# Pre-norm causal ALiBi attention plus top-1 routed experts

A Trainium2 kernel in raw Bass, and a series of changes to it. Each change is traced through the code, then its result is given.

The kernel projects and routes the tokens, runs attention over eight groups of four heads, multiplies routed rows by expert weights and combines the results. In `attend`, each group has 40 rounds of one query chunk and one key block. The tensor engine first scores queries against keys into `max_ps`, masked on the diagonal, for the row maxima, then scores keys against queries into `score_ps`; the scalar engine takes the exponentials into four `probs` slots, and the tensor engine accumulates `y_ps` and `den_ps`. Gpsimd adds pairs of off-diagonal rounds into `pair_sum`, the vector engine takes the maxima and the inverses, and the sync queue moves data. Explicit semaphore counts such as `scored`, `exp_done`, `pv_done` and `accs_left` order the engines.

## The inputs

The reference program's inputs, by name, type and shape:

~~~text
L0_attn_x: float32 [2, 2048, 512]
L0_attn_W_qkv: float32 [512, 1536]
L0_attn_W_o: float32 [512, 512]
L0_ffn_wg: float32 [512, 8]
L0_ffn_W: float32 [8, 512, 512]
L0_ffn_b: float32 [8, 512]
~~~

## The kernel

This version passes the check below. Parts that the changes do not touch are left out, as marked.

~~~python
from contextlib import ExitStack
import numpy as np
import concourse.bass as bass
from concourse import mybir
from concourse.alu_op_type import AluOpType as ALU
F32 = mybir.dt.float32
F32R = mybir.dt.float32r
BF16 = mybir.dt.bfloat16
I32 = mybir.dt.int32
ACT = mybir.ActivationFunctionType
AX = mybir.AxisListType
P = 128
B, S, D = 2, 2048, 512
H, DH = 16, 32
E = 8
N = B * S
CH = 512
NCH = N // CH
TPC = CH // P
NT = N // P
KC = D // P
HG = P // DH
G = B * H // HG
GB = H // HG
QT = S // P
QC = S // CH
SLOT_TILES = NT + E - 1
SLOTS = (SLOT_TILES + 1) * P
Y_BUFS = 2
EPS = 1e-5
NEG = -1e30
SCALE = float(np.float32(1.0) / np.sqrt(np.float32(DH)))
SLOPES = [float(np.float32(2.0) ** (np.float32(-8.0) / np.float32(i))) for i in range(1, H + 1)]
ROW_ALIBI = 3 * DH
ROW_MAX = ROW_ALIBI + 2
ROWS = ROW_MAX + 2
ROUNDS = [(c, jb) for c in range(QC) for jb in range(TPC * (c + 1))]
NR = len(ROUNDS)
MAX_UNITS = [(i, kc, hh) for i in range(QT) for kc in range(i // TPC + 1) for hh in range(HG)]
NMU = len(MAX_UNITS)
NSU = NR * HG
S_BANKS, M_BANKS, P_SLOTS = 3, 3, 4
PAIR_OF = {}
for _r, (_c, _jb) in enumerate(ROUNDS):
    if _jb < TPC * _c:
        PAIR_OF[_r] = len(PAIR_OF) // 2
NPAIR = len(PAIR_OF) // 2
PAIR_LAST = {p: r for r, p in PAIR_OF.items()}
LAST_ROUND = [max(r for r, (cc, _) in enumerate(ROUNDS) if cc == c) for c in range(QC)]
UNIT, FOLD, TURN, SPLIT = "unit", "fold", "turn", "split"
OF_CHUNK = [[u for u, (i, _, _) in enumerate(MAX_UNITS) if i // TPC == c] for c in range(QC)]
def spread(events, rounds):
    n = len(rounds)
    return {r: events[len(events) * k // n:len(events) * (k + 1) // n] for k, r in enumerate(rounds)}
def units_of(dg, *chunks):
    return [(dg, UNIT, u) for c in chunks for u in OF_CHUNK[c]]
def plan(parts, chains):
    out = [[] for _ in range(NR)]
    for part in parts:
        for r, events in part.items():
            out[r] += events
    for dg, c, r in chains:
        out[r] = [(dg, FOLD, c), *out[r], (dg, TURN, c)]
        out[r + 1] = [(dg, SPLIT, c), *out[r + 1]]
    return out
AHEAD = 9
RATE = NMU // NR
STREAM = units_of(1, *range(QC))
EARLY = STREAM[:RATE * (NR - AHEAD)]
LATE = [(0, UNIT, u) for _, _, u in STREAM[RATE * (NR - AHEAD):]]
PLAN_MID = plan([spread(LATE, range(0, AHEAD)), spread(EARLY, range(AHEAD, NR))],
                [(0, 3, AHEAD), (1, 0, AHEAD + 4), (1, 1, AHEAD + 12), (1, 2, AHEAD + 24)])
PLAN_LAST = plan([spread(LATE, range(0, AHEAD))], [(0, 3, AHEAD)])
PLAN_BEFORE = [units_of(0, 0) + [(0, FOLD, 0)] + units_of(0, 1)[:8] + [(0, TURN, 0), (0, SPLIT, 0)] + units_of(0, 1)[8:]]
PLAN_FIRST = plan([spread(units_of(0, 2), range(0, 9)), spread(units_of(0, 3), range(9, 20)),
                   spread(EARLY, range(20, NR))],
                  [(0, 1, 0), (0, 2, 9), (0, 3, 20), (1, 0, 23), (1, 1, 28), (1, 2, 36)])
def max_banks(this, before, ahead):
    mine = [e for events in this for e in events if e[1] in (UNIT, TURN)]
    theirs = [e for events in before for e in events if e[1] in (UNIT, TURN)]
    out = {}
    for k, e in enumerate(mine):
        bank = (len(mine) - 1 - k) % M_BANKS
        last = None
        if k >= M_BANKS:
            last = mine[k - M_BANKS]
# ... lines 87 to 89 left out
        out[e] = bank, last
    return out
BANKS_BEFORE = max_banks(PLAN_BEFORE, [], 0)
BANKS_FIRST = max_banks(PLAN_FIRST, PLAN_BEFORE, 0)
BANKS_MID = max_banks(PLAN_MID, PLAN_MID, 1)
BANKS_LAST = max_banks(PLAN_LAST, PLAN_MID, 1)
def plan_of(g, last):
    if last:
        return PLAN_LAST, BANKS_LAST
    if isinstance(g, int) and g == 0:
        return PLAN_FIRST, BANKS_FIRST
    return PLAN_MID, BANKS_MID
LEAVE_AT = {(LAST_ROUND[c] + 1) % NR: ((LAST_ROUND[c] + 1) // NR, c) for c in range(QC)}
QUARTERS = 4
INVERT_AT = {(LAST_ROUND[c] + 2 + k) % NR: ((LAST_ROUND[c] + 2 + k) // NR, c, k)
             for c in range(QC) for k in range(QUARTERS)}
Y_BEFORE_PAIR = {min([p for p in range(NPAIR) if PAIR_LAST[p] > (LAST_ROUND[c] + 2 + QUARTERS) % NR] or [NPAIR]):
                 ((LAST_ROUND[c] + 2 + QUARTERS) // NR, c) for c in range(QC)}
class Memory:
    pass
def wait_past(eng, sem, count):
    if not isinstance(count, int) or count > 0:
        eng.wait_ge(sem, count)
def earlier_user(u, ring, per_group):
    if u >= ring:
        return 0, u - ring
    return 1, max(v for v in range(per_group) if v % ring == u % ring)
def prenorm_alibi_attention_plus_top1_experts(nc, x, w_qkv, w_o, w_g, w_e, b_e, out):
    m = Memory()
    m.x, m.out = x.rearrange("b s d -> (b s) d"), out.rearrange("b s d -> (b s) d")
    m.w_qkv, m.w_o, m.w_g, m.w_e, m.b_e = w_qkv, w_o, w_g, w_e, b_e
    m.q_hi_d = nc.dram_tensor("q_hi_d", [G, P, S], F32).ap()
    m.q_lo_d = nc.dram_tensor("q_lo_d", [G, P, S], F32).ap()
    m.k_hi_d = nc.dram_tensor("k_hi_d", [G, P, S], F32).ap()
    m.k_lo_d = nc.dram_tensor("k_lo_d", [G, P, S], F32).ap()
    m.v_d = nc.dram_tensor("v_d", [N, D], F32).ap()
    m.xn_d = nc.dram_tensor("xn_d", [N, D], F32).ap()
    m.y_d = nc.dram_tensor("y_d", [G, P, S], F32).ap()
    m.slot_x_d = nc.dram_tensor("slot_x_d", [SLOTS, D], F32).ap()
    m.slot_y_d = nc.dram_tensor("slot_y_d", [SLOT_TILES * P, D], F32).ap()
    m.k_rows_d = nc.dram_tensor("k_rows_d", [4, H, S], F32).ap()
    m.q_rows_d = nc.dram_tensor("q_rows_d", [6, HG, S], F32).ap()
    with ExitStack() as held:
        def sb(name, shape, dt):
            return held.enter_context(nc.sbuf_tensor(name, shape, dt))
        m.ident = sb("ident", [P, P], F32)
        m.ident_bf = sb("ident_bf", [P, P], BF16)
        m.mask_qk = sb("mask_qk", [P, P], BF16)
        m.mask_kq = sb("mask_kq", [P, P], BF16)
        m.ones = sb("ones", [P, DH], F32)
# ... lines 140 to 145 left out
        with ExitStack() as c:
            with nc.sbuf_tensor("w_nat", [P, 2, E, KC, D], F32) as m.w_nat:
                pass
            m.q_aug = c.enter_context(nc.sbuf_tensor("q_aug", [P, 2, HG, S], F32R))
            m.k_aug = c.enter_context(nc.sbuf_tensor("k_aug", [P, 2, HG, S], F32R))
            attend(nc, m)
            right = lambda n, s, d: held.enter_context(nc.sbuf_tensor(n, s, d, side="right"))
# ... lines 153 to 157 left out
def project_and_route(nc, m):
    NQK = 2 * D // P
    NG = NQK + TPC
    BANKS = 4
    AHEAD = 6
    NV = 12
    EIGHTS = P // H
    KEYS = S // EIGHTS
    ZEROED = 2
    with ExitStack() as c:
        sb = lambda n, s, d: c.enter_context(nc.sbuf_tensor(n, s, d))
        pb = lambda n, s, d: c.enter_context(nc.psum_tensor(n, s, d))
        sem = lambda n: c.enter_context(nc.semaphore(n))
# ... lines 171 to 253 left out
        w_hi_done, w_lo_done, wg_done = sem("w_hi_done"), sem("w_lo_done"), sem("wg_done")
        blank, ident_done, cols_set, cols_loaded, filled, tables = (
            sem("blank"), sem("ident_done"), sem("cols_set"), sem("cols_loaded"), sem("filled"), sem("tables"))
        rows_stored, zeros_stored = sem("rows_stored"), sem("zeros_stored")
        made, logits_ready, shifted, exp_done, step_done, hot_ready, counted = (
            sem("made"), sem("logits_ready"), sem("shifted"), sem("exp_done"), sem("step_done"), sem("hot_ready"),
            sem("counted"))
        def chunk_pairs(eng, body):
            body(0, 0, True)
            body(0, 1, True)
            with eng.Fori(1, NCH // 2 - 1) as i:
                body(i, 0, True)
                body(i, 1, True)
            body(NCH // 2 - 1, 0, True)
            body(NCH // 2 - 1, 1, False)
        with nc.Block() as block:
            @block.sync
            def _(sp):
                x_c = m.x.rearrange("(c a p) d -> c p a d", a=TPC, p=P)
                xn_c = m.xn_d.rearrange("(c a p) d -> c p a d", a=TPC, p=P)
                v_c = m.v_d.rearrange("(n p) d -> n p d", p=P)
                sp.dma_start(xt[:, 0], x_c[0]).then_inc(x_loaded[0], 16)
                for k in range(KC):
                    sp.dma_start(w_f[:, k], m.w_qkv[k * P:(k + 1) * P, :]).then_inc(w_loaded[k], 16)
                    if k == 0:
                        sp.dma_start(wg_f[:], m.w_g.rearrange("(k p) n -> p k n", p=P)).then_inc(wg_loaded, 16)
                sp.dma_start(xt[:, 1], x_c[1]).then_inc(x_loaded[1], 16)
                def body(i, half, more):
                    ch = 2 * i + half
                    batch, cc = i // (QC // 2), (i % (QC // 2)) * 2 + half
                    sp.wait_ge(xn_done, (ch + 1) * TPC)
                    sp.dma_start(xn_c[ch], xn[:, half]).then_inc(xn_stored[half], 16)
                    if not isinstance(i, int) or i < NCH // 2 - 1:
                        sp.dma_start(xt[:, half], x_c[ch + 2]).then_inc(x_loaded[half], 16)
                    for e in range(NQK):
                        hi_d, lo_d = (m.q_hi_d, m.q_lo_d) if e < NQK // 2 else (m.k_hi_d, m.k_lo_d)
                        g = batch * GB + e % GB
                        sp.wait_ge(copied, ch * NG + e + 1)
                        sp.dma_start(hi_d[g, :, bass.ts(cc, CH)], st_hi[:, e % BANKS].bitcast(F32)).then_inc(hi_stored[e % BANKS], 16)
                        sp.wait_ge(lo_done, ch * NQK + e + 1)
                        sp.dma_start(lo_d[g, :, bass.ts(cc, CH)], st_lo[:, e % BANKS].bitcast(F32)).then_inc(lo_stored[e % BANKS], 16)
                    for a in range(TPC):
                        sp.wait_ge(copied, ch * NG + NQK + a + 1)
                        sp.dma_start(v_c[ch * TPC + a], st_v[:, a % 2]).then_inc(v_stored[a % 2], 16)
                chunk_pairs(sp, body)
                for s in (*hi_stored, *lo_stored):
                    sp.wait_ge(s, 16 * NCH * NQK // BANKS)
                for s in v_stored:
                    sp.wait_ge(s, 16 * NCH * TPC // 2)
                for s in xn_stored:
                    sp.wait_ge(s, 16 * NCH // 2)
            @block.gpsimd
            def _(pool):
                for t in (m.ident, m.ident_bf, m.mask_qk, m.mask_kq):
                    nc.gpsimd.memset(t[:], 0.0).then_inc(blank, 1)
                pool.wait_ge(blank, 4)
                for t in (m.ident, m.ident_bf):
                    nc.gpsimd.affine_select(out=t[:], in_=t[:], compare_op=ALU.not_equal, fill=1.0, base=0,
                                            pattern=[[-1, P]], channel_multiplier=1).then_inc(ident_done, 1)
                nc.gpsimd.affine_select(out=m.mask_qk[:], in_=m.mask_qk[:], compare_op=ALU.is_ge, fill=NEG, base=0,
                                        pattern=[[-1, P]], channel_multiplier=1)
                nc.gpsimd.affine_select(out=m.mask_kq[:], in_=m.mask_kq[:], compare_op=ALU.is_ge, fill=NEG, base=0,
                                        pattern=[[1, P]], channel_multiplier=-1)
                nc.gpsimd.memset(m.ones[:], 1.0)
                for h in range(H):
                    here = slice(h * EIGHTS, (h + 1) * EIGHTS)
                    nc.gpsimd.memset(cols_row[0:1, 0, here], SLOPES[h]).then_inc(cols_set, 1)
                    nc.gpsimd.memset(cols_row[0:1, 1, here], float(h * S)).then_inc(cols_set, 1)
                pool.wait_ge(cols_set, 2 * H)
                pool.dma_start(slope_col[:, 0:1], cols_row[0:1, 0, :]).then_inc(cols_loaded, 16)
                pool.dma_start(passed_col[:, 0:1], cols_row[0:1, 1, :]).then_inc(cols_loaded, 16)
                nc.gpsimd.memset(one_f[:], 1.0).then_inc(filled, 1)
                nc.gpsimd.memset(zero_f[:], 0.0).then_inc(filled, 1)
                nc.gpsimd.memset(tri[:], 1.0).then_inc(made, 1)
                nc.gpsimd.memset(ones_bf[:], 1.0).then_inc(made, 1)
                nc.gpsimd.iota(rank_i[:], [[-1, E]], base=E, channel_multiplier=0).then_inc(made, 1)
                nc.gpsimd.iota(full_i[:], [[P, NT]], base=0, channel_multiplier=0).then_inc(made, 1)
                nc.gpsimd.iota(tile_i[:], [[1, SLOT_TILES]], base=0, channel_multiplier=0).then_inc(made, 1)
                pool.wait_ge(made, 5)
                nc.gpsimd.affine_select(out=tri[:], in_=tri[:], compare_op=ALU.is_gt, fill=0.0, base=0,
                                        pattern=[[1, P]], channel_multiplier=-1).then_inc(made, 1)
                pool.wait_ge(filled, 2)
                q_row, k_row = (t.rearrange("r h (s n) -> r (h s) n", n=KEYS) for t in (m.q_rows_d, m.k_rows_d))
# ... lines 337 to 340 left out
                for r in (2, 3, 4, 5):
                    pool.dma_start(q_row[r], zero_f[0:HG * EIGHTS, 0:KEYS]).then_inc(rows_stored, 16)
                nc.gpsimd.iota(key_i[:], [[1, KEYS]], base=0, channel_multiplier=KEYS).then_inc(tables, 1)
                nc.gpsimd.iota(rel_i[:], [[P, QT]], base=-P * (QT - TPC), channel_multiplier=1).then_inc(tables, 1)
                nc.gpsimd.iota(first_i[:], [[CH, QC], [0, TPC]], base=0, channel_multiplier=0).then_inc(tables, 1)
                pool.wait_ge(tables, 3)
                nc.gpsimd.tensor_copy(key_all[:], key_i[:]).then_inc(tables, 1)
# ... lines 348 to 350 left out
                pool.wait_ge(cols_loaded, 32)
                nc.gpsimd.tensor_scalar(key_f[:], key_all[:], passed_col[:, 0:1], None, ALU.subtract).then_inc(tables, 1)
                pool.wait_ge(tables, 7)
                nc.gpsimd.tensor_scalar(sk[:], key_f[:], slope_col[:, 0:1], None, ALU.mult).then_inc(tables, 1)
                pool.wait_ge(tables, 8)
                nc.gpsimd.tensor_copy(sk_hi[:], sk[:]).then_inc(tables, 1)
# ... lines 357 to 362 left out
                for h in range(H):
                    nc.gpsimd.tensor_scalar(m.alibi_bias[:, bass.ts(h, QT)], rel_f[:], SLOPES[h], None, ALU.mult)
                    nc.gpsimd.tensor_scalar(shift[:, h // HG, h % HG], first_f[:].rearrange("p (c i) -> p c i", c=QC),
                                            SLOPES[h], None, ALU.mult)
                slots = m.slot_x_d.rearrange("(n p) d -> p n d", p=P)
                for n in range(0, SLOTS // P, ZEROED):
# ... lines 369 to 376 left out
            def _(dve):
                def norm(ch, i, half):
# ... lines 379 to 386 left out
                    dve.wait_ge(var_done, v + 3)
                    nc.vector.tensor_scalar(mean[:], mean2[:], 0.5, None, ALU.mult).then_inc(var_done, 1)
                    nc.vector.tensor_tensor(diff_sq[:], diff[:], diff[:], ALU.mult).then_inc(var_done, 1)
                    dve.wait_ge(var_done, v + 5)
# ... lines 391 to 416 left out
                def step(ins):
                    steps[0] += 1
                    ins.then_inc(step_done, 1)
                    dve.wait_ge(step_done, steps[0])
                def by_tile(a):
                    return a.unsqueeze(2).to_broadcast([P, NT, E])
# ... lines 423 to 549 left out
            def _(pe):
# ... lines 551 to 558 left out
                def body(i, half, more):
# ... lines 560 to 567 left out
                    for n in range(NG):
# ... lines 569 to 575 left out
                        if n == NQK and not more:
                            pe.wait_ge(hot_ready, 1)
                            nc.tensor.matmul(rank_ps, tri[:], hot_bf[:], start=True, stop=True)
                            nc.tensor.matmul(total_ps, ones_bf[:], hot_bf[:], start=True, stop=True).then_inc(counted, 1)
                        if n == 0:
                            wait_past(pe, copied, ch * NG)
# ... lines 582 to 598 left out
def attend(nc, m):
    with ExitStack() as c:
        sb = lambda n, s, d: c.enter_context(nc.sbuf_tensor(n, s, d))
        pb = lambda n, s, d: c.enter_context(nc.psum_tensor(n, s, d))
        sem = lambda n: c.enter_context(nc.semaphore(n))
# ... lines 604 to 632 left out
        AUG = 16 * 8
        MAX_ROWS = 16 * (1 + 2 * HG)
        def groups(eng, step):
            step(0, 0, True, False)
            step(1, 1, False, False)
            with eng.Fori(1, G // 2 - 1) as i:
                step(2 * i, 0, False, False)
                step(2 * i + 1, 1, False, False)
            step(G - 2, 0, False, False)
            step(G - 1, 1, False, True)
        def base(eng, g, per_group):
            if isinstance(g, int):
                return g * per_group
# ... lines 646 to 648 left out
        with nc.Block() as block:
            @block.sync
            def _(sp):
                def load_qk(g, half, here, loaded):
# ... lines 653 to 658 left out
                    sp.dma_start(k_aug[ROW_ALIBI:ROWS, half, :, here].bitcast(F32),
                                 m.k_rows_d.rearrange("r (g h) n -> g r h n", h=HG)[gb][:, :, here]).then_inc(loaded, 16)
                    sp.dma_start(q_aug[ROW_ALIBI:ROWS, half, :, here].bitcast(F32), m.q_rows_d[0:4, :, here]).then_inc(loaded, 16)
                def load(g, half):
                    wait_past(sp, pv_done, (g - 1) * NR)
# ... lines 664 to 673 left out
                def max_rows(g, cc, half):
                    n, here = g * QC + cc, slice(cc * CH, (cc + 1) * CH)
                    sp.wait_ge(max_lo_done, n + 1)
                    sp.dma_start(q_aug[ROW_ALIBI:ROW_MAX, half, :, here].bitcast(F32), m.q_rows_d[4:6, :, here]).then_inc(
                        max_rows_loaded[cc % 2], 16)
                    for row, part in ((ROW_MAX, max_hi), (ROW_MAX + 1, max_lo)):
# ... lines 680 to 685 left out
                def step(g, half, first, last):
                    if first:
                        max_rows(0, 1, 0)
                        load(1, 1)
                    elif not last:
                        load(g + 1, 1 - half)
                    else:
                        sp.wait_ge(pv_done, g * NR)
                        for e in range(E):
                            sp.dma_start(m.w_nat[:, 1 - e // (E // 2), e % (E // 2)], m.w_e[e].rearrange("(k p) n -> p k n", p=P)).then_inc(
                                experts_loaded, 16)
                    if first:
                        y_out(g, 0)
                        max_rows(g, 2, half)
                        y_out(g, 1)
                        max_rows(g, 3, half)
                        max_rows(g + 1, 0, 1 - half)
                        max_rows(g + 1, 1, 1 - half)
                        y_out(g, 2)
                        max_rows(g + 1, 2, 1 - half)
                        return
                    y_out(g - 1, QC - 1)
                    y_out(g, 0)
                    max_rows(g, 3, half)
                    if not last:
                        max_rows(g + 1, 0, 1 - half)
                    y_out(g, 1)
                    if not last:
                        max_rows(g + 1, 1, 1 - half)
                    y_out(g, 2)
                    if last:
                        y_out(g, 3)
                    else:
                        max_rows(g + 1, 2, 1 - half)
# ... lines 720 to 726 left out
            def _(pool):
# ... lines 728 to 736 left out
                for k, buffer in enumerate((q_aug, k_aug)):
                    rows_sb = buffer[:, 1].bitcast(F32).rearrange("p h (n d) -> p (h n) d", d=D)
                    pool.wait_ge(xn_loaded[k], 16)
                    for n in range(NT // 2):
                        t = k * NT // 2 + n
                        pool.indirect_dma_start(
                            m.slot_x_d, bass.IndirectOffsetOnAxis(ap=m.slot[:, t:t + 1], axis=0),
                            rows_sb[:, n], None).then_inc(slots_stored, 16)
                def normalise(g, cc):
                    n = g * QC + cc
                    pool.wait_ge(inverted, (n + 1) * QUARTERS)
                    nc.gpsimd.tensor_tensor(y_sb[:, cc % 2], y_sb[:, cc % 2], den_sb[:, cc % 2], ALU.mult).then_inc(y_done, 1)
                def step(g, half, first, last):
                    if not last:
                        bias_of(g + 1, 1 - half)
                    exps, used = base(pool, g, NSU), base(pool, g, NPAIR)
                    for p in range(NPAIR + 1):
                        if p in Y_BEFORE_PAIR:
                            back, cc = Y_BEFORE_PAIR[p]
                            if not (first and back):
                                normalise(g - back, cc)
                        if p == NPAIR:
                            break
                        r1 = PAIR_LAST[p]
                        s0, s1 = (r1 - 1) % P_SLOTS, r1 % P_SLOTS
                        if not (first and p < 2):
                            pool.wait_ge(pair_used, used + (p - 1))
                        for hh in range(HG):
                            pool.wait_ge(exp_done, exps + (r1 * HG + hh + 1))
                            nc.gpsimd.tensor_tensor(pair_sum[:, p % 2, hh], probs[:, s0, hh], probs[:, s1, hh],
                                                    ALU.add).then_inc(pair_added, 1)
# ... lines 768 to 770 left out
            def _(dve):
# ... lines 772 to 774 left out
                def take_max(u, bank, units):
# ... lines 776 to 778 left out
                    nc.vector.tensor_reduce(part_max[:, hh * QT + i, kc:kc + 1], max_ps[:, bank, 0:w], AX.X,
                                            ALU.max).then_inc(max_taken, 1)
                def fold(g, cc, units):
                    n = g * QC + cc
                    dve.wait_ge(max_taken, units + (OF_CHUNK[cc][-1] + 1))
                    nc.vector.tensor_reduce(row_max[:].rearrange("p (h i) -> p h i", h=HG),
                                            part[:, :, cc * TPC:(cc + 1) * TPC, 0:cc + 1], AX.X, ALU.max).then_inc(folded, 1)
                    wait_past(dve, max_turned, n)
                    dve.wait_ge(folded, n + 1)
                    nc.vector.tensor_tensor(neg_max[:, 0:HG * TPC], m.max_shift[:, bass.ts(n % (GB * QC), HG * TPC)], row_max[:],
                                            ALU.subtract).then_inc(neg_done, 1)
                def low_rows(g, cc, bank):
                    dve.wait_ge(max_hi_done, g * QC + cc + 1)
                    nc.vector.tensor_tensor(max_lo[:, cc % 2], max_ps[0:HG * TPC, bank, 0:P], max_hi[:, cc % 2].bitcast(F32),
                                            ALU.subtract).then_inc(max_lo_done, 1)
                def maxima(events, banks, g, units):
                    for dg, kind, n in events:
                        if kind == UNIT:
                            take_max(n, banks[dg, kind, n][0], units[dg])
                        elif kind == FOLD:
                            fold(g + dg, n, units[dg])
                        elif kind == SPLIT:
                            low_rows(g + dg, n, banks[dg, TURN, n][0])
# ... lines 802 to 805 left out
                def step(g, half, first, last):
                    events, banks = plan_of(g, last)
                    units = base(dve, g, NMU), None if last else base(dve, g + 1, NMU)
                    for r in range(NR):
                        maxima(events[r], banks, g, units)
                        if r in INVERT_AT:
                            back, cc, k = INVERT_AT[r]
                            if not (first and back):
                                invert(g - back, cc, k)
                maxima(PLAN_BEFORE[0], BANKS_BEFORE, 0, (0, None))
                groups(dve, step)
                for k in range(QUARTERS):
                    invert(G - 1, QC - 1, k)
            @block.scalar
            def _(act):
                def maxima(events, banks, g):
                    for dg, kind, n in events:
                        if kind == SPLIT:
                            act.wait_ge(max_turned, (g + dg) * QC + n + 1)
                            wait_past(act, max_rows_loaded[n % 2], MAX_ROWS * ((g + dg) * (QC // 2) + n // 2))
                            nc.scalar.activation(max_hi[:, n % 2], max_ps[0:HG * TPC, banks[dg, TURN, n][0], 0:P],
                                                 ACT.Copy).then_inc(max_hi_done, 1)
                def leave(g, cc):
                    act.wait_ge(pv_done, g * NR + LAST_ROUND[cc] + 1)
                    wait_past(act, y_stored[cc % 2], 16 * (g * (QC // 2) + cc // 2))
                    nc.scalar.activation(y_sb[:, cc % 2], y_ps[:], ACT.Copy).then_inc(accs_left, 1)
                    nc.scalar.activation(den_sb[:, cc % 2], den_ps[:], ACT.Copy).then_inc(accs_left, 1)
                def step(g, half, first, last):
                    events, banks = plan_of(g, last)
                    act.wait_ge(bias_ready, g + 1)
                    units, rounds, adds = base(act, g, NSU), base(act, g, NR), base(act, g, NPAIR * HG)
                    for r, (cc, jb) in enumerate(ROUNDS):
                        maxima(events[r], banks, g)
                        off = max(0, jb - TPC * cc) * P
                        back, e = earlier_user(r, P_SLOTS, NR)
                        if not (first and back):
                            act.wait_ge(pv_done, rounds + (e + 1 - back * NR))
                            if e in PAIR_OF:
                                act.wait_ge(pair_added, adds + ((PAIR_OF[e] + 1 - back * NPAIR) * HG))
                        dist = jb - TPC * cc + QT - TPC
                        for hh in range(HG):
                            act.wait_ge(scored, units + (r * HG + hh + 1))
                            nc.scalar.activation(probs[:, r % P_SLOTS, hh, off:CH],
                                                 score_ps[:, (r * HG + hh) % S_BANKS, off:CH], ACT.Exp,
                                                 bias=bias[:, half, hh * QT + dist:hh * QT + dist + 1]).then_inc(exp_done, 1)
                        if r in LEAVE_AT:
                            back, done = LEAVE_AT[r]
                            if not (first and back):
                                leave(g - back, done)
                maxima(PLAN_BEFORE[0], BANKS_BEFORE, 0)
                groups(act, step)
                leave(G - 1, QC - 1)
            @block.tensor
            def _(pe):
                def bank_free(event, g, taken):
                    if event:
                        dg, kind, n = event
                        if kind == UNIT:
                            pe.wait_ge(max_taken, taken[dg] + (n + 1))
                        else:
                            pe.wait_ge(max_lo_done, (g + dg) * QC + n + 1)
                def max_unit(half, u, bank):
                    i, kc, hh = MAX_UNITS[u]
                    w = min(CH, (i + 1) * P - kc * CH)
                    diag = kc == i // TPC
                    last = nc.tensor.matmul(max_ps[:, bank, 0:w], q_aug[0:ROW_MAX, half, hh, i * P:(i + 1) * P],
                                            k_aug[0:ROW_MAX, half, hh, kc * CH:kc * CH + w], start=True, stop=not diag)
                    if diag:
                        last = nc.tensor.matmul(max_ps[:, bank, w - P:w], m.ident_bf[:], m.mask_qk[:], start=False, stop=True)
                    last.then_inc(max_scored, 1)
                def maxima(events, banks, g, half, taken):
                    for dg, kind, n in events:
                        if (dg, kind, n) == (1, UNIT, 0):
                            pe.wait_ge(aug_loaded[1 - half], AUG * ((g + 1) // 2 + 1))
                        bank, earlier = banks[dg, kind, n]
                        bank_free(earlier, g, taken)
                        if kind == UNIT:
                            max_unit((half + dg) % 2, n, bank)
                        else:
                            pe.wait_ge(neg_done, (g + dg) * QC + n + 1)
                            nc.tensor.transpose(max_ps[:, bank, 0:P], neg_max[:], m.ident[:]).then_inc(max_turned, 1)
                def score_unit(half, r, hh, first, exps):
                    cc, jb = ROUNDS[r]
                    off = max(0, jb - TPC * cc) * P
                    diag = jb >= TPC * cc
                    u = r * HG + hh
                    back, e = earlier_user(u, S_BANKS, NSU)
                    if not (first and back):
                        pe.wait_ge(exp_done, exps + (e + 1 - back * NSU))
                    last = nc.tensor.matmul(score_ps[:, u % S_BANKS, off:CH], k_aug[0:ROWS, half, hh, jb * P:(jb + 1) * P],
                                            q_aug[0:ROWS, half, hh, cc * CH + off:(cc + 1) * CH], start=True, stop=not diag)
                    if diag:
                        last = nc.tensor.matmul(score_ps[:, u % S_BANKS, off:off + P], m.ident_bf[:], m.mask_kq[:],
                                                start=False, stop=True)
                    last.then_inc(scored, 1)
                def pair_product(p, start, adds):
                    for hh in range(HG):
                        pe.wait_ge(pair_added, adds + (p * HG + hh + 1))
                        last = nc.tensor.matmul(den_ps[hh * DH:(hh + 1) * DH, :], m.ones[:], pair_sum[:, p % 2, hh],
                                                start=start, stop=False)
                    last.then_inc(pair_used, 1)
                def value_products(g, half, r, exps, adds):
                    cc, jb = ROUNDS[r]
                    off = max(0, jb - TPC * cc) * P
                    final = r == LAST_ROUND[cc]
                    if jb == 0:
                        wait_past(pe, accs_left, 2 * (g * QC + cc))
                    pe.wait_ge(exp_done, exps + (r + 1) * HG)
                    if r - 2 in PAIR_LAST.values():
                        p = PAIR_OF[r - 2]
                        pair_product(p, ROUNDS[r - 2] == (cc, 1), adds)
                    if r not in PAIR_OF:
                        for hh in range(HG):
                            nc.tensor.matmul(den_ps[hh * DH:(hh + 1) * DH, off:CH], m.ones[:],
                                             probs[:, r % P_SLOTS, hh, off:CH], start=jb == 0, stop=final)
                    for hh in range(HG):
                        last = nc.tensor.matmul(y_ps[hh * DH:(hh + 1) * DH, off:CH],
                                                v_sb[:, half, jb, hh * DH:(hh + 1) * DH],
                                                probs[:, r % P_SLOTS, hh, off:CH], start=jb == 0, stop=final)
                    last.then_inc(pv_done, 1)
                def step(g, half, first, last):
                    if first:
                        pe.wait_ge(aug_loaded[0], AUG)
                    pe.wait_ge(v_loaded[half], 16 * (g // 2 + 1))
                    exps, adds = base(pe, g, NSU), base(pe, g, NPAIR * HG)
                    taken = base(pe, g, NMU), None if last else base(pe, g + 1, NMU)
                    plan, banks = plan_of(g, last)
                    for r in range(NR + 1):
                        events = [e for e in plan[r] if e[1] in (UNIT, TURN)] if r < NR else []
                        if r < NR and ROUNDS[r][1] == 0:
                            cc = ROUNDS[r][0]
                            pe.wait_ge(max_rows_loaded[cc % 2], MAX_ROWS * (g * (QC // 2) + cc // 2 + 1))
                        for hh in range(HG):
                            if r < NR:
                                score_unit(half, r, hh, first, exps)
                            maxima(events[len(events) * hh // HG:len(events) * (hh + 1) // HG], banks, g, half, taken)
                        if r:
                            value_products(g, half, r - 1, exps, adds)
                pe.wait_ge(first_loaded, AUG)
                maxima([e for e in PLAN_BEFORE[0] if e[1] in (UNIT, TURN)], BANKS_BEFORE, 0, 0, (0, None))
                groups(pe, step)
def run_experts(nc, m):
    with ExitStack() as c:
        sb = lambda n, s, d: c.enter_context(nc.sbuf_tensor(n, s, d))
        pb = lambda n, s, d: c.enter_context(nc.psum_tensor(n, s, d))
        sem = lambda n: c.enter_context(nc.semaphore(n))
        wT_hi, wT_lo = (t[:].rearrange("p a h n -> p (a h n)").rearrange("p (e k d) -> p e k d", e=E, k=KC)
                        for t in (m.q_aug, m.k_aug))
        w_nat = [m.w_nat[:, 1, e] for e in range(E // 2)] + [m.w_nat[:, 0, e] for e in range(E // 2)]
        w_order = [*range(E // 2, E), *range(E // 2)]
        bias_all = sb("bias_all", [P, E, D], F32)
        rows = sb("rows", [P, 2, D], F32)
        rT_hi = sb("rT_hi", [P, 2, KC, P], F32R)
        rT_lo = sb("rT_lo", [P, 2, KC, P], F32R)
        y_rows = sb("y_rows", [P, 2, D], F32)
        turn_ps = pb("turn_ps", [P, 8, D], F32)
        prod_ps = turn_ps[:, 2:4]
        b_loaded = sem("b_loaded")
# ... lines 964 to 970 left out
        NW = E * KC
        WO_AT = 1
        def is_tile(j, n):
            return isinstance(j, int) and j == n
        def tile_pairs(eng, body):
            body(0, 0, 0, True)
            body(1, 0, 1, True)
            with eng.Fori(1, SLOT_TILES // 2) as i:
                body(2 * i, i, 0, True)
                body(2 * i + 1, i, 1, True)
            body(SLOT_TILES - 1, SLOT_TILES // 2, 0, False)
        with nc.Block() as block:
            x_t = m.slot_x_d.rearrange("(n p) d -> n p d", p=P)
            y_t = m.slot_y_d.rearrange("(n p) d -> n p d", p=P)
            @block.sync
            def _(sp):
                sp.dma_start(bias_all[:], m.b_e.partition_broadcast(P)).then_inc(b_loaded, 16)
                sp.dma_start(rows[:, 0], x_t[0]).then_inc(rows_loaded[0], 16)
                sp.dma_start(rows[:, 1], x_t[1]).then_inc(rows_loaded[1], 16)
                def body(j, i, half, more):
                    if more:
                        sp.wait_ge(r_turned, j + 1)
                        sp.dma_start(rows[:, half], x_t[j + 2]).then_inc(rows_loaded[half], 16)
                tile_pairs(sp, body)
                sp.wait_ge(rows_loaded[1], 16 * (SLOT_TILES // 2 + 1))
            @block.gpsimd
            def _(pool):
                pool.dma_start(m.yT[:, 0], m.w_o.rearrange("(k p) n -> p k n", p=P)).then_inc(wo_loaded, 16)
                pool.dma_start(m.yT[:, 1], y_chunk(m, 1)).then_inc(y_loaded, 16)
                def body(j, i, half, more):
                    pool.wait_ge(y_done, j + 1)
                    pool.dma_start(y_t[j], y_rows[:, half]).then_inc(y_stored[half], 16)
                    if is_tile(j, WO_AT):
                        pool.wait_ge(wo_lo_done, 1)
                        pool.dma_start(m.yT[:, 0], y_chunk(m, 0)).then_inc(y_loaded, 16)
                tile_pairs(pool, body)
                pool.wait_ge(y_loaded, 16 * Y_BUFS)
                pool.wait_ge(y_stored[0], 16 * ((SLOT_TILES + 1) // 2))
                pool.wait_ge(y_stored[1], 16 * (SLOT_TILES // 2))
            @block.scalar
            def _(act):
                for u in range(NW):
                    act.wait_ge(turned, u + 1)
                    nc.scalar.activation(wT_hi[:, w_order[u // KC], u % KC], turn_ps[:, u % 8], ACT.Copy).then_inc(hi_done, 1)
                def high_part(j, half):
                    act.wait_ge(r_turned, j + 1)
                    wait_past(act, prod_done, j - 1)
                    nc.scalar.activation(rT_hi[:, half], turn_ps[:, half].rearrange("p (k n) -> p k n", n=P),
                                         ACT.Copy).then_inc(r_hi_done, 1)
                def body(j, i, half, more):
                    if more:
                        high_part(j + 1, 1 - half)
                    if is_tile(j, WO_AT):
                        act.wait_ge(wo_loaded, 16)
                        nc.scalar.activation(m.wo_hi[:], m.yT[:, 0], ACT.Copy).then_inc(wo_hi_done, 1)
                high_part(0, 0)
                tile_pairs(act, body)
# ... lines 1028 to 1085 left out
def y_chunk(m, ch):
    return m.y_d.rearrange("(b g) p (c n) -> b c p g n", b=B, n=CH)[ch // QC, ch % QC]
def combine(nc, m):
    BUFS = 4
    with ExitStack() as c:
        sb = lambda n, s, d: c.enter_context(nc.sbuf_tensor(n, s, d))
        pb = lambda n, s, d: c.enter_context(nc.psum_tensor(n, s, d))
        sem = lambda n: c.enter_context(nc.semaphore(n))
# ... lines 1094 to 1110 left out
            def _(sp):
                def load_x(ch):
                    wait_past(sp, added, (ch - BUFS + 1) * TPC)
                    sp.dma_start(x_sb[:, ch % BUFS], x_c[ch]).then_inc(x_loaded[ch % BUFS], 16)
                def load_y(ch):
                    sp.wait_ge(yT_lo_done, ch - Y_BUFS + 1)
                    sp.dma_start(m.yT[:, ch % Y_BUFS], y_chunk(m, ch)).then_inc(yT_loaded[ch % Y_BUFS], 16)
                for ch in range(BUFS - 1):
                    load_x(ch)
                load_y(Y_BUFS)
                for ch in range(NCH):
                    if ch + BUFS - 1 < NCH:
                        load_x(ch + BUFS - 1)
                    if ch + Y_BUFS + 1 < NCH:
                        load_y(ch + Y_BUFS + 1)
                    sp.wait_ge(out_done, (ch + 1) * TPC)
                    sp.dma_start(o_c[ch], o_sb[:, ch % 2]).then_inc(out_stored[ch % 2], 16)
                for s in out_stored:
                    sp.wait_ge(s, 16 * NCH // 2)
            @block.gpsimd
            def _(pool):
                for ch in range(NCH):
                    wait_past(pool, out_done, (ch - BUFS + 1) * TPC)
                    for a in range(TPC):
                        pool.indirect_dma_start(
                            e_sb[:, ch % BUFS, a], None, m.slot_y_d,
                            bass.IndirectOffsetOnAxis(ap=m.slot[:, bass.ds(ch * TPC + a, 1)], axis=0)).then_inc(
                                e_loaded[ch % BUFS], 16)
            @block.scalar
            def _(act):
                for ch in range(NCH):
                    if ch >= Y_BUFS:
                        act.wait_ge(yT_loaded[ch % Y_BUFS], 16 * (ch // Y_BUFS))
                    wait_past(act, attn_done, (ch - 1) * TPC)
                    nc.scalar.activation(yT_hi[:, ch % 2], m.yT[:, ch % Y_BUFS], ACT.Copy).then_inc(yT_hi_done, 1)
# ... lines 1146 to 1169 left out
            def _(pe):
                for ch in range(NCH):
                    pe.wait_ge(yT_lo_done, ch + 1)
                    for a in range(TPC):
                        n = ch * TPC + a
                        wait_past(pe, added, n + 1 - 2 * TPC)
                        for k in range(KC):
                            for p, (y_part, w_part) in enumerate(((yT_hi, m.wo_hi), (yT_lo, m.wo_hi), (yT_hi, m.wo_lo))):
                                last = nc.tensor.matmul(attn_ps[:, n % (2 * TPC)], y_part[:, ch % 2, k, a * P:(a + 1) * P],
                                                        w_part[:, k], start=(k == 0 and p == 0), stop=(k == KC - 1 and p == 2))
                        last.then_inc(attn_done, 1)
def kernel(**inputs):
# ... lines 1182 to 1186 left out
    for name in names:
        a = np.ascontiguousarray(inputs[name])
        arrays[f"in_{name}"] = a
        args.append(nc.dram_tensor(f"in_{name}", a.shape, mybir.dt.from_np(a.dtype), kind="ExternalInput").ap())
    args.append(nc.dram_tensor("out_rows", (B, S, D), F32, kind="ExternalOutput").ap())
# ... lines 1192 to 1195 left out
~~~

## The check

Each version is built for the chip and then run in the instruction-level simulator with its race detector on. The run must end, and the outputs must be finite and agree with the reference within bounds. A version can fail by a data race (a PSUM bank conflict among them), a semaphore race, a deadlock, NaN or inf, wrong values, a read of memory that it has not written, or a refusal by the build. The simulator fills memory that was never written with NaN and refuses most reads of bytes that still belong to an earlier tile.

## Change 1, to the kernel above

~~~diff
--- before.py
+++ after.py
@@ -904,24 +904,32 @@
                         last = nc.tensor.matmul(den_ps[hh * DH:(hh + 1) * DH, :], m.ones[:], pair_sum[:, p % 2, hh],
                                                 start=start, stop=False)
                     last.then_inc(pair_used, 1)
-                def value_products(g, half, r, exps, adds):
+                def probs_of(g, r, exps):
                     cc, jb = ROUNDS[r]
-                    off = max(0, jb - TPC * cc) * P
-                    final = r == LAST_ROUND[cc]
                     if jb == 0:
                         wait_past(pe, accs_left, 2 * (g * QC + cc))
                     pe.wait_ge(exp_done, exps + (r + 1) * HG)
+                def has_row_sums(r):
+                    return r not in PAIR_OF or r - 2 in PAIR_LAST.values()
+                def row_sums(g, r, exps, adds):
+                    cc, jb = ROUNDS[r]
+                    off = max(0, jb - TPC * cc) * P
+                    probs_of(g, r, exps)
                     if r - 2 in PAIR_LAST.values():
-                        p = PAIR_OF[r - 2]
-                        pair_product(p, ROUNDS[r - 2] == (cc, 1), adds)
+                        pair_product(PAIR_OF[r - 2], ROUNDS[r - 2] == (cc, 1), adds)
                     if r not in PAIR_OF:
                         for hh in range(HG):
                             nc.tensor.matmul(den_ps[hh * DH:(hh + 1) * DH, off:CH], m.ones[:],
-                                             probs[:, r % P_SLOTS, hh, off:CH], start=jb == 0, stop=final)
+                                             probs[:, r % P_SLOTS, hh, off:CH], start=jb == 0, stop=r == LAST_ROUND[cc])
+                def value_products(g, half, r, exps):
+                    cc, jb = ROUNDS[r]
+                    off = max(0, jb - TPC * cc) * P
+                    if not has_row_sums(r):
+                        probs_of(g, r, exps)
                     for hh in range(HG):
                         last = nc.tensor.matmul(y_ps[hh * DH:(hh + 1) * DH, off:CH],
                                                 v_sb[:, half, jb, hh * DH:(hh + 1) * DH],
-                                                probs[:, r % P_SLOTS, hh, off:CH], start=jb == 0, stop=final)
+                                                probs[:, r % P_SLOTS, hh, off:CH], start=jb == 0, stop=r == LAST_ROUND[cc])
                     last.then_inc(pv_done, 1)
                 def step(g, half, first, last):
                     if first:
@@ -939,10 +947,13 @@
                             if r < NR:
                                 score_unit(half, r, hh, first, exps)
                             maxima(events[len(events) * hh // HG:len(events) * (hh + 1) // HG], banks, g, half, taken)
+                            if r and hh == HG // 2 - 1 and has_row_sums(r - 1):
+                                row_sums(g, r - 1, exps, adds)
                         if r:
-                            value_products(g, half, r - 1, exps, adds)
+                            value_products(g, half, r - 1, exps)
                 pe.wait_ge(first_loaded, AUG)
-                maxima([e for e in PLAN_BEFORE[0] if e[1] in (UNIT, TURN)], BANKS_BEFORE, 0, 0, (0, None))
+                events = [e for e in PLAN_BEFORE[0] if e[1] in (UNIT, TURN)]
+                maxima(events, BANKS_BEFORE, 0, 0, (0, None))
                 groups(pe, step)
 def run_experts(nc, m):
     with ExitStack() as c:
~~~

On the tensor engine, the change splits `value_products` into `probs_of`, `row_sums` and the value matmuls, and issues the row sums between the next round's score units. Two things are to be checked: whether every wait in `row_sums` on `exp_done`, `accs_left` and `pair_added` can be met by work already issued, and whether each round's first read of `probs` still follows its `probs_of` waits.

`row_sums(g, r - 1, exps, adds)` is issued at `hh` 1, behind score units 0 and 1 of round `r`. Its `exp_done` count covers round `r - 1`, whose four score units went out one trip earlier, and whose `probs` slot needs `pv_done` of round `r - 5` and, if that round is paired, its adds. A `SPLIT` ahead of those exponentials needs a turn from trip `r - 2` or earlier. `accs_left` is waited for at rounds 0, 4, 12 and 24; of these only round 0 has row sums. It needs `leave(g - 1, 3)`, which follows round 0's exponentials and the previous group's last value product. A pair product comes two rounds after `PAIR_LAST[p]`; its adds need older exponentials and `pair_used` of pair `p - 2`, issued at least four rounds earlier. Gpsimd runs `normalise` before pairs 1, 2, 5 and 9, and those calls need inverses that the vector engine makes at least five rounds before the pair's product. No wait in `row_sums` needs units 2 and 3 of round `r`.

`has_row_sums` decides where `probs_of` is called: at the top of `row_sums` if true, before the `y_ps` matmuls if false. Each round therefore has one call ahead of its first read. Trip 40 still runs the `hh` loop, so `row_sums` of round 39 precedes its value product. The Trainium skill (TensorE) has matmuls complete in program order, so `pv_done` still covers `den_ps`.

Verdict: it passes the check.

Result: the version passed the check.

## Change 2, to the kernel above

~~~diff
--- before.py
+++ after.py
@@ -304,16 +304,14 @@
                     sp.wait_ge(s, 16 * NCH // 2)
             @block.gpsimd
             def _(pool):
-                for t in (m.ident, m.ident_bf, m.mask_qk, m.mask_kq):
+                for t in (m.ident, m.ident_bf, m.mask_qk):
                     nc.gpsimd.memset(t[:], 0.0).then_inc(blank, 1)
-                pool.wait_ge(blank, 4)
+                pool.wait_ge(blank, 3)
                 for t in (m.ident, m.ident_bf):
                     nc.gpsimd.affine_select(out=t[:], in_=t[:], compare_op=ALU.not_equal, fill=1.0, base=0,
                                             pattern=[[-1, P]], channel_multiplier=1).then_inc(ident_done, 1)
                 nc.gpsimd.affine_select(out=m.mask_qk[:], in_=m.mask_qk[:], compare_op=ALU.is_ge, fill=NEG, base=0,
                                         pattern=[[-1, P]], channel_multiplier=1)
-                nc.gpsimd.affine_select(out=m.mask_kq[:], in_=m.mask_kq[:], compare_op=ALU.is_ge, fill=NEG, base=0,
-                                        pattern=[[1, P]], channel_multiplier=-1)
                 nc.gpsimd.memset(m.ones[:], 1.0)
                 for h in range(H):
                     here = slice(h * EIGHTS, (h + 1) * EIGHTS)
~~~

The change removes the gpsimd memset and `affine_select` of `m.mask_kq` and lowers the wait on `blank` from 4 to 3. Two things are to be checked: whether the wait on `blank` covers every memset that the remaining `affine_select` calls read, and whether each mask that `max_unit` and `score_unit` read is written with its causal pattern beforehand.

The memset loop now runs over `m.ident`, `m.ident_bf` and `m.mask_qk`, each with `.then_inc(blank, 1)`, so `blank` ends at 3 and `pool.wait_ge(blank, 3)` passes only after all three. The three `affine_select` calls behind that wait read exactly those three tiles, and the later one on `tri` waits on `made`. The first place holds.

`max_unit` reads `m.mask_qk`, which is still zeroed and then given its pattern. `score_unit` reads `m.mask_kq`, and the change takes away both its zeroing and the `affine_select` that puts `NEG` below the diagonal, where the key (the row) is later than the query (the column). The tile stays allocated and nothing fills it ahead of its use.

The read comes in the first score unit of `attend`. `ROUNDS[0]` is `(0, 0)`, so `diag = jb >= TPC * cc` is `0 >= 0`, true for unit 0 of the first group. After the score matmul with `stop=not diag`, the second matmul streams `m.mask_kq[:]` against `m.ident_bf` into `score_ps[:, 0, 0:128]`. Its moving operand is all 128 by 128 elements of memory that was never written.

Verdict: it reads memory that it has not written, or goes out of bounds.

Result: the version read memory that it had not written, or went out of bounds.

~~~text
RuntimeError: Attempt to read data for sbuf tensor mask_kq (id: 9) accessed memory that's uninitialized
~~~

## Change 3, on top of change 1

~~~diff
--- before.py
+++ after.py
@@ -887,17 +887,13 @@
                 def score_unit(half, r, hh, first, exps):
                     cc, jb = ROUNDS[r]
                     off = max(0, jb - TPC * cc) * P
-                    diag = jb >= TPC * cc
                     u = r * HG + hh
                     back, e = earlier_user(u, S_BANKS, NSU)
                     if not (first and back):
                         pe.wait_ge(exp_done, exps + (e + 1 - back * NSU))
-                    last = nc.tensor.matmul(score_ps[:, u % S_BANKS, off:CH], k_aug[0:ROWS, half, hh, jb * P:(jb + 1) * P],
-                                            q_aug[0:ROWS, half, hh, cc * CH + off:(cc + 1) * CH], start=True, stop=not diag)
-                    if diag:
-                        last = nc.tensor.matmul(score_ps[:, u % S_BANKS, off:off + P], m.ident_bf[:], m.mask_kq[:],
-                                                start=False, stop=True)
-                    last.then_inc(scored, 1)
+                    nc.tensor.matmul(score_ps[:, u % S_BANKS, off:CH], k_aug[0:ROWS, half, hh, jb * P:(jb + 1) * P],
+                                     q_aug[0:ROWS, half, hh, cc * CH + off:(cc + 1) * CH], start=True,
+                                     stop=True).then_inc(scored, 1)
                 def pair_product(p, start, adds):
                     for hh in range(HG):
                         pe.wait_ge(pair_added, adds + (p * HG + hh + 1))
~~~

The change makes `score_unit` issue one score matmul per unit, with `stop=True` and the `scored` increment, and drops the `m.mask_kq` matmul for diagonal blocks. Two things are to be checked: whether `scored` rises exactly once per unit, after the last write to its `score_ps` bank, and whether keys later than their query in a diagonal block add nothing to `den_ps` and `y_ps`.

Each unit now has one matmul, carrying `.then_inc(scored, 1)`. That gives four increments a round and 160 a group, which match the scalar engine's wait `units + (r * HG + hh + 1)`. The increment sits on the unit's only write to its bank, so `scored` is still right.

In a diagonal block the 128 columns from `off` hold queries with keys on both sides of them. `max_unit` still adds `m.mask_qk`, so the maximum subtracted through the `ROW_MAX` rows covers only keys up to the query. The scores now carry no `NEG`, and `den_ps` and `y_ps` take `probs` from these rounds directly, so later keys do enter.

They enter far above the maximum. For `jb = TPC * cc`, `dist` is 12 and `rel_i` equals the key's row, 0 to 127, scaled by `SLOPES[h]`. The last head's slope is 2^-0.5, or 0.707: key 127 against query 0 gains 89.8, plus a difference of scaled products. Float32 `ACT.Exp` overflows above 88.7, so wherever that difference stays above about -1.1 the exponential read from `score_ps` becomes infinite. Each of the two groups with this head has 16 diagonal blocks in which this can happen.

Verdict: it produces NaN or inf.

Result: the version produced NaN or inf.

~~~text
NonfiniteError: dt.float32@score_ps_set+1024:[[1536, 128], [1, 512]]_acted has 1 nonfinite elements, 0.00152587890625%
~~~
